# A change to a kernel

A Trainium2 kernel in raw Bass. Each change is traced through the code before it is run; then its result is given, and at the end why.

## The inputs

From the reference program:

~~~python
kernel_name = 'mk_gnn_preln_d1_gnn_r8_6d8190'
_drawn_inputs = setup_inputs
def setup_inputs(seed: int=0):
    np.random.seed(seed)
    _w = jnp.asarray
    def _rec_inputs():
        import jax
        import jax.numpy as jnp
        _gk = jax.random.key(seed)
        x = -0.0006008 + 1.001 * jax.random.normal(jax.random.fold_in(_gk, 1), (6250, 256), jnp.float32)
        _s = jax.random.randint(jax.random.fold_in(_gk, 2), (50000,), 0, 6250, jnp.int32)
        _d = jax.random.randint(jax.random.fold_in(_gk, 3), (50000,), 0, 6250, jnp.int32)
        _loop = jnp.arange(6250, dtype=jnp.int32)
        src = jnp.concatenate([_s, _d, _loop])
        dst = jnp.concatenate([_d, _s, _loop])
        _o = jnp.argsort(dst, stable=True)
        src = src[_o]
        dst = dst[_o]
        edge_attr_256 = -0.000128692 + 0.999872 * jax.random.normal(jax.random.fold_in(_gk, 12), (106250, 256), jnp.float32)
        return (x, src, dst, edge_attr_256)
    x, src, dst, edge_attr_256 = _rec_inputs()
    def _L0_gnn_setup():
        import jax, jax.numpy as jnp
        import numpy as np
        N_NODES = 1250
        N_EDGES = 20000
        D_IN = 256
        D_EDGE = 256
        D_HID = 256
        D_OUT = 256
        key = jax.random.key(seed)
        ks = jax.random.split(key, 12)
        s = 1.0 / np.sqrt(D_IN)
        se = 1.0 / np.sqrt(D_EDGE)
        sh = 1.0 / np.sqrt(D_HID)
        return {'nfeat': jax.random.normal(ks[0], (N_NODES, D_IN), dtype=jnp.float32), 'efeat': jax.random.normal(ks[1], (N_EDGES, D_EDGE), dtype=jnp.float32), 'src': jax.random.randint(ks[2], (N_EDGES,), 0, N_NODES, dtype=jnp.int32), 'dst': jax.random.randint(ks[3], (N_EDGES,), 0, N_NODES, dtype=jnp.int32), 'Wq': jax.random.uniform(ks[4], (D_IN, D_HID), jnp.float32, -s, s), 'bq': jax.random.uniform(ks[5], (D_HID,), jnp.float32, -s, s), 'Wk': jax.random.uniform(ks[6], (D_IN, D_HID), jnp.float32, -s, s), 'bk': jax.random.uniform(ks[7], (D_HID,), jnp.float32, -s, s), 'We': jax.random.uniform(ks[8], (D_EDGE, D_HID), jnp.float32, -se, se), 'be': jax.random.uniform(ks[9], (D_HID,), jnp.float32, -se, se), 'Wr': jax.random.uniform(ks[10], (D_HID, D_OUT), jnp.float32, -sh, sh), 'br': jax.random.uniform(ks[11], (D_OUT,), jnp.float32, -sh, sh)}
    _L0_gnn_all = _L0_gnn_setup()
    _L0_gnn_in = {k: v for k, v in _L0_gnn_all.items() if k in ('Wq', 'bq', 'Wk', 'bk', 'We', 'be', 'Wr', 'br')}
    del _L0_gnn_all
    return {'x': x, 'src': src, 'dst': dst, 'edge_attr_256': edge_attr_256, 'L0_gnn_Wq': _L0_gnn_in['Wq'], 'L0_gnn_bq': _L0_gnn_in['bq'], 'L0_gnn_Wk': _L0_gnn_in['Wk'], 'L0_gnn_bk': _L0_gnn_in['bk'], 'L0_gnn_We': _L0_gnn_in['We'], 'L0_gnn_be': _L0_gnn_in['be'], 'L0_gnn_Wr': _L0_gnn_in['Wr'], 'L0_gnn_br': _L0_gnn_in['br']}
def setup_inputs(seed=0):
    import zlib
    import numpy as np
    out = dict(_drawn_inputs(seed))
    spreads = {}
    factors = {'L0_gnn_br': 6.673}
    for name, (base, spread) in spreads.items():
        noise = np.random.default_rng([zlib.crc32(name.encode()), seed]).standard_normal(out[name].shape)
        drawn = base * np.exp(spread * noise) if base else spread * noise
        out[name] = jnp.asarray(drawn.astype(out[name].dtype))
    for name, factor in factors.items():
        out[name] = (out[name] * factor).astype(out[name].dtype)
    return out
~~~

## The kernel

This version passes the check below. Parts that the changes do not touch are left out, as marked.

~~~python
import numpy as np
import concourse.bass as bass
from concourse import mybir
from contextlib import ExitStack
LANES = 128
NODES = 6250
EDGES = 106250
D = 256
HALVES = D // LANES
BLOCKS = 52
ROWS = BLOCKS * LANES
TILES = 4
GROUP = TILES * LANES
GROUPS = -(-EDGES // GROUP)
UNROLL = 4
BODIES = GROUPS // UNROLL
CHUNKS = 2
GPART = GROUPS // CHUNKS
WIN = 48
PASSES = -(-NODES // WIN)
NO_NODE = -1
EPS = 1e-5
NODE_BLOCKS = 50
NODE_PAIRS = NODE_BLOCKS // 2
FIRST_PAIRS = 2
PAIR_ORDER = tuple(range(FIRST_PAIRS, NODE_PAIRS)) + tuple(range(FIRST_PAIRS))
BLOCK_ORDER = tuple(2 * v + i for v in PAIR_ORDER for i in range(2))
EDGE_PAIRS = TILES // 2
ALL_PAIRS = NODE_PAIRS + EDGE_PAIRS
ALL_BLOCKS = 2 * ALL_PAIRS
NORM_PARTS = ((0, 4), (4, 8), (8, 16), (16, 28), (28, 40), (40, NODE_BLOCKS), (NODE_BLOCKS, ALL_BLOCKS))
NODE_PARTS = len(NORM_PARTS) - 1
FIRST_PAIR = tuple(a // 2 for a, _ in NORM_PARTS)
NRING = 4
FIRST_Q = NRING
Q_BODIES = NODE_BLOCKS - FIRST_Q
Q_SPAN = 2 * LANES - WIN
CLEARS = 10
BR_LO = 32
STATS_AHEAD = 8
STATS_OF_PAIR = (4, 4) + (3,) * 8 + (4, 3, 3)
VECTOR_CLEARS = 7
POOL_FROM = 5
VECTOR_PAIRS = range(14, 20)
ROOT_STEPS = (None, 1, 3, 7, 13, 16, None)
INVERSE_STEPS = (None, 1, 4, 8, 14, 17, None)
LEAD = 2
WARM_TURNS = 40
WARM_BETWEEN = 8
WARM_LAST = 20
EMPTY_BLOCK = -(-NODES // LANES)
EMPTY_STEP = PAIR_ORDER.index(EMPTY_BLOCK // 2)
FIRST_IDX = UNROLL
STATIC_BODIES = BODIES - 2
OUT_LAG = 6
OUT_BODIES = BODIES - OUT_LAG
TAIL = tuple(range(OUT_BODIES, -(-NODES // LANES)))
OUT_SPAN = (OUT_LAG - 2) * LANES
LAST_TILES = -(-EDGES // LANES) - (GROUPS - 1) * TILES
# ... lines 60 to 65 left out
def gnn_program(nc, x, dst_groups, dst_lanes, src_lanes, edges, Wq, bq, Wk, bk, We, be, Wr, br, out):
    F32, F32R = mybir.dt.float32, mybir.dt.float32r
    I32, I16, U32 = mybir.dt.int32, mybir.dt.int16, mybir.dt.uint32
    ALU, ACT, AX = mybir.AluOpType, mybir.ActivationFunctionType, mybir.AxisListType
    k_table = nc.dram_tensor("k_table", (EMPTY_BLOCK * LANES, D), F32, kind="Internal").ap()
    q_table = nc.dram_tensor("q_table", (2, NODE_BLOCKS * LANES, D), F32R, kind="Internal").ap()
    rel_table = nc.dram_tensor("rel_table", (GROUPS, GROUP), I16, kind="Internal").ap()
    range_table = nc.dram_tensor("range_table", (2, GROUPS), F32, kind="Internal").ap()
# ... lines 74 to 78 left out
    with ctx:
        def sb(name, shape, dt):
            return ctx.enter_context(nc.sbuf_tensor(name, shape, dt))
        def pb(name, shape):
            return ctx.enter_context(nc.psum_tensor(name, shape, F32))
        def sem(name):
            return ctx.enter_context(nc.semaphore(name))
# ... lines 86 to 103 left out
        before = sb("before", [LANES, 1], F32)
# ... lines 105 to 124 left out
        def norm_of(a, part):
            return a[:, NORM_PARTS[part][0]:NORM_PARTS[part][1]]
        def at(a, k):
            return a[:, k:k + 1]
# ... lines 129 to 133 left out
        edge_hi = sb("edge_hi", [LANES, 2, HALVES, GROUP], F32R)
        edge_lo = sb("edge_lo", [LANES, 2, HALVES, GROUP], F32R)
        k_rows = sb("k_rows", [LANES, 4, TILES, D], F32)
        idx = sb("idx", [LANES, 4, TILES], I32)
        q_win = sb("q_win", [2 * WIN + 2, 4, D], F32R)
        rel_row = sb("rel_row", [2 * WIN, 4, GROUP], I16)
        pick = sb("pick", [2 * WIN + 2, 2, GROUP], F32R)
        send = sb("send", [LANES, 2, TILES, WIN], F32R)
        pre = sb("pre", [LANES, 2, TILES * D], F32)
        m_hi = sb("m_hi", [LANES, 2, TILES * D], F32R)
        m_lo = sb("m_lo", [LANES, 2, TILES * D], F32R)
        x_edge = edge[:, UNROLL - 1].rearrange("p h e -> p (h e)").rearrange("p (t d) -> p t d", d=D)
        x_all = ft[:].rearrange("p h r -> p (h r)").rearrange("p (b d) -> p b d", d=D)
        out_x = pre[:, 0].rearrange("p (s d) -> p s d", d=D)
        result = pre[:, 1].rearrange("p (s d) -> p s d", d=D)
        k_out = k_rows[:, 0:2].rearrange("p s t d -> p (s t d)").rearrange("p (v n) -> p v n", n=2 * D)
        q_parts = m_hi[:].rearrange("p s (b d) -> p b s d", d=D)
        dst_g = pre[0:GPART, 0, :].bitcast(I32).rearrange("p (c e) -> p c e", c=CHUNKS)
        w_raw = k_rows[:, 2].rearrange("p t d -> p (t d)").rearrange("p (h n) -> p h n", h=HALVES)
        we_raw = k_rows[:, 3, 0:HALVES]
        wr_raw = k_rows[:, 3, HALVES:2 * HALVES]
        sum_rows = sb("sum_rows", [LANES, 2, D], F32)
        bias_raw = sb("bias_raw", [1, 3, D], F32)
        br_raw = sum_rows[:, 0, :]
        xq, hq = hn[:, 0, :], hn[:, 1, :]
        q_next = hn[:, 2:4, :].bitcast(F32R)
        def pair_ring(own, more):
            own = own[:].rearrange("p (a b) d -> p a (b d)", a=2)
            more = more.rearrange("p (a n) -> p a n", a=2)
            return (own[:, 0], own[:, 1], more[:, 0], more[:, 1])
# ... lines 164 to 168 left out
        p_sum = pb("p_sum", [LANES, 2, 512])
# ... lines 170 to 245 left out
        s_pre = sem("pre_ready")
        s_mhi = sem("m_hi_ready")
        s_mlo = sem("m_lo_ready")
        s_sum = sem("sum_done")
        s_part = sem("part_ready")
        s_turn = sem("part_transposed")
# ... lines 252 to 263 left out
        def after(eng, semaphore, n):
            if isinstance(n, int) and n < 0:
                return
            eng.wait_ge(semaphore, n + 1)
        def k_stored(eng, i):
            if i < 0:
                return
            eng.wait_ge(s_kstore[i % NRING], 16 * (i // NRING + 1 + (1 if i == NODE_PAIRS - 1 else 0)))
        def one_block(blocks, b):
            if isinstance(b, int):
                return blocks[b]
            return blocks[bass.ds(b, 1)].rearrange("a p d -> (a p) d")
        def one(t, b):
            return t[:, bass.ds(b, 1), :].rearrange("p b d -> p (b d)")
        def visit(it, u):
            body, slot = it + u // UNROLL, u % UNROLL
            return body, slot, body * UNROLL + slot, body // BODIES, body % BODIES
        def window_start(eng, w, ps):
            if isinstance(ps, int) and ps == 0:
                return w
            return nc.s_assert_within(eng.snap(w + ps * WIN), 0, NODE_BLOCKS * LANES - WIN, skip_runtime_bounds_check_because=(
                "either there is one pass, or the window table is all zeros"))
        def passes_of(eng):
            eng.wait_ge(s_tab, 1)
            return eng.value_load(more_passes[0:1, 0:1], min_val=0, max_val=PASSES - 1) * BODIES + BODIES
        def pairs_of_passes(eng):
            eng.wait_ge(s_tab, 1)
            return eng.value_load(more_passes[0:1, 0:1], min_val=0, max_val=PASSES - 1) * (BODIES // 2) + BODIES // 2
        SPAN_STEPS = 2 * CHUNKS + 10
        PREP_STEPS = SPAN_STEPS + 4 + CHUNKS + 2
        def out_block(it):
            return (it + OUT_BODIES) % BODIES
# ... lines 296 to 299 left out
        def clear(eng, ops, c):
            eng.wait_ge(s_hn0, (ready_at[c] + 1) // 2)
            eng.wait_ge(s_hn1, ready_at[c] // 2)
            ops.memset(x_all[:, clear_blocks[c], :], 0.0).then_inc(s_cleared, 1)
        def k_place(i, j):
            if i == NODE_PAIRS - 1 and j == 1:
                return p_turn[:, 1, 0:D]
            return p_sum[:, i % 2, j * D:(j + 1) * D]
        def x_rows(k):
            return x_all[:, BLOCK_ORDER[k], :] if k < NODE_BLOCKS else x_edge[:, k - NODE_BLOCKS, :]
        block = ctx.enter_context(nc.Block())
        @block.sync
        def _(sp):
            def load_x(c):
                first, end = NORM_PARTS[c]
                for b0, b1 in ((first + FIRST_Q, min(end + FIRST_Q, NODE_BLOCKS)), (0, end - Q_BODIES)):
                    if b0 < b1:
                        sp.dma_start(x_all[:, b0:b1, :], x_blocks[b0:b1].rearrange("b p d -> p b d"))\
                            .then_inc(s_x[c], 16)
            def load_weight(w_ap, dst, loaded):
                sp.dma_start(dst, w_ap.rearrange("(h p) n -> p h n", p=LANES)).then_inc(loaded, 16)
# ... lines 321 to 327 left out
            def store_k(i):
                v = PAIR_ORDER[i]
                if i == EMPTY_STEP:
                    after(sp, s_kcopy, 2 * i + 1)
                    sp.dma_start(k_blocks[2 * v], k_out[:, i % NRING, 0:D]).then_inc(s_kstore[i % NRING], 16)
                else:
                    after(sp, s_kcopy, 2 * i + 1)
                    sp.dma_start(k_blocks[2 * v:2 * v + 2].rearrange("b p d -> p b d"),
                                 k_out[:, i % NRING, :].rearrange("p (b d) -> p b d", d=D))\
                        .then_inc(s_kstore[i % NRING], 16)
            def store_first_q(v):
                after(sp, s_qhi, 2 * v + 1)
                after(sp, s_qlo, 2 * v + 1)
                for b in (2 * v, 2 * v + 1):
                    sp.dma_start(q_blocks[:, b].rearrange("s p d -> p s d").bitcast(F32),
                                 q_parts[:, b].bitcast(F32)).then_inc(s_qfirst[v], 16)
            def load_edge(it, u):
                body, slot, n, _, gb = visit(it, u)
                after(sp, s_elo, n - 4)
                g = gb * UNROLL + slot
                src = edges[g] if isinstance(g, int) else edges[bass.ds(g, 1)].rearrange("a p h e -> (a p) h e")
                sp.dma_start(edge[:, slot], src).then_inc(s_edge[slot], 16)
# ... lines 350 to 386 left out
            def load_row(it, u):
                body, slot, n, _, gb = visit(it, u)
                after(sp, s_pick, n - 4)
                g = gb * UNROLL + slot
                sp.dma_start(rel_row[:, slot, :], rel_table[bass.ds(g, 1), :].to_broadcast([2 * WIN, GROUP]))\
                    .then_inc(s_row[slot], 16)
            def load_window(it, u):
                body, slot, n, ps, gb = visit(it, u)
                g = gb * UNROLL + slot
                w = sp.value_load(win_tab[0:1, bass.ds(g, 1)], min_val=0, max_val=NODES - WIN)
                w0 = window_start(sp, w, ps)
                after(sp, s_prod, n - 4)
                for s in range(2):
                    sp.dma_start(q_win[s * WIN:(s + 1) * WIN, slot, :].bitcast(F32),
                                 q_table[s, bass.ds(w0, WIN), :].bitcast(F32)).then_inc(s_win[slot], 16)
            def load_next_x(it):
                source = one_block(x_blocks, it + FIRST_Q)
                after(sp, s_hq, it - 1)
                sp.dma_start(xq, source).then_inc(s_xq, 16)
            def store_next_q(it):
                if isinstance(it, int):
                    target = q_blocks[:, it + FIRST_Q].rearrange("s p d -> p s d")
                else:
                    target = q_blocks[:, bass.ds(it + FIRST_Q, 1)].rearrange("s a p d -> (a p) s d")
                after(sp, s_qnhi, it)
                after(sp, s_qnlo, it)
                sp.dma_start(target.bitcast(F32), q_next.bitcast(F32)).then_inc(s_qnext, 16)
# ... lines 414 to 429 left out
            def load_out_x(it):
                source = one_block(x_blocks, out_block(it))
                after(sp, s_fin, it - 1)
                sp.dma_start(out_x[:, 0, :], source).then_inc(s_xo, 16)
            def store_out(it):
                target = one_block(out_blocks, out_block(it))
                after(sp, s_fin, it)
                sp.dma_start(target, result[:, 0, :]).then_inc(s_out, 16)
# ... lines 438 to 454 left out
            def later_loads(it):
                for u in range(UNROLL):
                    load_edge(it, u)
                    load_row(it, u)
                    load_window(it, u)
                    if u == 3:
                        store_out(it - 2)
                        load_out_x(it - 1)
# ... lines 463 to 480 left out
        def _(pool):
            linked = [0]
            def link(ins):
                linked[0] += 1
                ins.then_inc(s_norm, 1)
                pool.wait_ge(s_norm, linked[0])
            nc.gpsimd.memset(ident[:], 0.0).then_inc(s_zero, 1)
# ... lines 488 to 496 left out
            def mean(part):
                blocks = slice(*NORM_PARTS[part])
                m = norm_of(minus_mean, part)
                pool.wait_ge(s_stats, NORM_PARTS[part][1])
                link(nc.gpsimd.tensor_tensor(m, stats[:, blocks, 1], stats[:, blocks, 4], ALU.add))
                nc.gpsimd.tensor_scalar(m, m, -0.5, None, ALU.mult).then_inc(s_mean, 1)
            def variance(part):
                blocks = slice(*NORM_PARTS[part])
                d, v = (norm_of(a, part) for a in (diff, var))
                link(nc.gpsimd.tensor_tensor(d, stats[:, blocks, 1], stats[:, blocks, 4], ALU.subtract))
                link(nc.gpsimd.tensor_tensor(d, d, d, ALU.mult))
                link(nc.gpsimd.tensor_scalar(d, d, D / 4.0, None, ALU.mult))
                link(nc.gpsimd.tensor_tensor(v, stats[:, blocks, 2], stats[:, blocks, 5], ALU.add))
                link(nc.gpsimd.tensor_tensor(v, d, v, ALU.add))
                nc.gpsimd.tensor_scalar(v, v, 1.0 / D, EPS, ALU.mult, ALU.add).then_inc(s_var, 1)
            def refine(part):
                d, v, r = (norm_of(a, part) for a in (diff, var, rstd))
                pool.wait_ge(s_var, part + 1)
                pool.wait_ge(s_inv, part + 1)
                link(nc.gpsimd.tensor_tensor(d, r, r, ALU.mult))
                link(nc.gpsimd.tensor_tensor(d, d, v, ALU.mult))
                link(nc.gpsimd.tensor_scalar(d, d, -0.5, 1.5, ALU.mult, ALU.add))
                nc.gpsimd.tensor_tensor(r, r, d, ALU.mult).then_inc(s_rstd, 1)
            def later_constants():
                nc.gpsimd.memset(bias_lanes[:].bitcast(F32), 0.0).then_inc(s_blank, 1)
                nc.gpsimd.memset(br_rows[:].bitcast(F32), 0.0).then_inc(s_blank, 1)
                pool.wait_ge(s_blank, 2)
                for row in (0, BR_LO):
                    nc.gpsimd.memset(bias_lanes[row:row + 1, :].bitcast(F32), 1.0).then_inc(s_blank, 1)
                    pool.wait_ge(s_blank, 3 if row == 0 else 4)
                nc.gpsimd.iota(body_base[:], pattern=[[LANES, BODIES], [0, UNROLL]], base=0, channel_multiplier=0,
                               allow_small_or_imprecise_dtypes=True).then_inc(s_later, 1)
            def pool_centre(i):
                k = 2 * i
                pool.wait_ge(s_mean, max(p for p, f in enumerate(FIRST_PAIR) if f <= i) + 1)
                if i in (POOL_FROM, VECTOR_PAIRS.stop):
                    pool.wait_ge(s_hn0, i)
                after(pool, s_hT, i - 2)
                nc.gpsimd.tensor_scalar(hn[:, k % NRING, :], x_rows(k), at(minus_mean, k), 0.0,
                                        ALU.add, ALU.max).then_inc(s_hn0, 1)
            for part in range(3):
                mean(part)
# ... lines 539 to 541 left out
            pool_clears = clears[:CLEARS - VECTOR_CLEARS]
            def gather_x(tiles):
                if tiles[0] == 0:
                    pool.wait_ge(s_src, 16)
                for j in tiles:
                    nc.gpsimd.indirect_dma_start(
                        out=x_edge[:, j, :], out_offset=None, in_=x,
                        in_offset=bass.IndirectOffsetOnAxis(ap=src_idx[:, 0, j:j + 1], axis=0),
                        engine_sem=s_wrote,
                    ).then_inc(s_xedge, 16)
# ... lines 552 to 590 left out
            for v in range(NODE_PAIRS - NRING, NODE_PAIRS):
                k_stored(pool, v)
            def gather(it, u, tiles=TILES):
                _, slot, n, _, _ = visit(it, u)
                first = isinstance(n, int) and n < FIRST_IDX
# ... lines 596 to 626 left out
        def _(act):
            def deviation(part):
                act.wait_ge(s_var, part + 1)
                nc.scalar.activation(norm_of(root, part), norm_of(var, part), ACT.Sqrt).then_inc(s_root, 1)
# ... lines 631 to 633 left out
            act.wait_ge(s_wk, 16)
            nc.scalar.activation(w_hi[:, :, 0:D], w_raw[:, :, 0:D], ACT.Copy).then_inc(s_wsplit, 1)
            def centre(i, j):
                k = 2 * i + j
                act.wait_ge(s_mean, max(p for p, f in enumerate(FIRST_PAIR) if f <= i) + 1)
                after(act, s_hT, i - 2)
                nc.scalar.activation(hn[:, k % NRING, :], x_rows(k), ACT.Relu,
                                     bias=at(minus_mean, k)).then_inc((s_hn0, s_hn1)[j], 1)
            def h_hi(i):
                after(act, s_hT, i)
                after(act, s_kp, i - NRING)
                nc.scalar.activation(pair_hi[i % NRING], p_turn[:, i % 2, :], ACT.Copy).then_inc(s_hhi, 1)
            def copy_k(i):
                act.wait_ge(s_rstd, max(p for p, f in enumerate(FIRST_PAIR) if f <= i) + 1)
# ... lines 648 to 653 left out
                if i == EMPTY_STEP:
                    nc.scalar.activation(k_out[:, i % NRING, 0:D], p_sum[:, i % 2, 0:D],
                                         ACT.Copy, scale=at(rstd, 2 * i)).then_inc(s_kcopy, 2)
                    return
                for j in range(2):
# ... lines 659 to 662 left out
                    nc.scalar.activation(target, k_place(i, j),
                                         ACT.Copy, scale=at(rstd, 2 * i + j)).then_inc(s_kcopy, 1)
                    if i == NODE_PAIRS - 1:
                        after(act, s_kcopy, 2 * i + j)
                        act.dma_start(k_blocks[2 * PAIR_ORDER[i] + j], k_out[:, i % NRING, j * D:(j + 1) * D])\
                            .then_inc(s_kstore[i % NRING], 16)
            def first_q_high(v):
                after(act, s_qp, v)
                for j in range(2):
                    nc.scalar.activation(q_parts[:, 2 * v + j, 0], p_first[:, v, j], ACT.Copy,
                                         scale=at(rstd, BLOCK_ORDER.index(2 * v + j))).then_inc(s_qhi, 1)
            def copy_idx(it, u):
                _, slot, n, _, gb = visit(it, u)
                nc.scalar.copy(idx[:, slot, :], src_idx[:, bass.ds(gb * UNROLL + slot, 1), :]
                               .rearrange("p a t -> p (a t)")).then_inc(s_idx, 1)
            def edge_high(it, u):
                body, slot, n, _, _ = visit(it, u)
                act.wait_ge(s_edge[slot], 16 * (body + 1))
                after(act, s_prod, n - 2)
                nc.scalar.activation(edge_hi[:, slot % 2], edge[:, slot], ACT.Copy).then_inc(s_ehi, 1)
            for i in range(2):
                for j in range(2):
                    centre(i, j)
            deviation(0)
            for i in range(NODE_PAIRS):
# ... lines 688 to 696 left out
                if i == 9:
                    act.wait_ge(s_wload, 16 * 4)
                    nc.scalar.activation(w_hi[:, :, D:2 * D], w_raw[:, :, D:2 * D], ACT.Copy).then_inc(s_wsplit, 1)
                if i == 14:
                    act.wait_ge(s_eload, 16 * 2)
                    nc.scalar.activation(we_hi[:], we_raw[:], ACT.Copy).then_inc(s_esplit, 1)
                if i == 19:
                    nc.scalar.activation(wr_hi[:], wr_raw[:], ACT.Copy).then_inc(s_rsplit, 1)
                if i == 20:
                    act.wait_ge(s_bias, 2)
                    nc.scalar.activation(bq_hi[:], bias_raw[:, 0, :], ACT.Copy).then_inc(s_bhi, 1)
            copy_k(NODE_PAIRS - 2)
            for i in range(NODE_PAIRS, ALL_PAIRS):
# ... lines 710 to 716 left out
            def make_pick(it, u):
                body, slot, n, ps, _ = visit(it, u)
                act.wait_ge(s_row[slot], 16 * (body + 1))
                after(act, s_pick, n - 1)
                if not isinstance(it, int):
                    act.sem_inc(s_go_act, 1)
                nc.scalar.activation(gap[:], rel_row[:, slot, :], ACT.Abs, scale=-1.0,
                                     bias=lane_node[:, bass.ds(ps, 1)]).then_inc(s_gap, 1)
                after(act, s_gap, n)
                nc.scalar.activation(pick[0:2 * WIN, slot % 2, :], gap[:], ACT.Relu, bias=1.0, scale=-1.0)\
                    .then_inc(s_pick, 1)
            def message_high(it, u, tiles=TILES):
                _, slot, n, _, _ = visit(it, u)
                cols = slice(0, tiles * D)
                after(act, s_pre, n)
                nc.scalar.activation(m_hi[:, slot % 2, cols], p_edge[:, slot % 2, cols], ACT.Relu).then_inc(s_mhi, 1)
            def take_sum(it, u):
                _, slot, n, _, _ = visit(it, u)
                after(act, s_sum, n)
                after(act, s_turn, n - 2)
                nc.scalar.activation(sum_rows[0:WIN, slot % 2, :], p_sum[0:WIN, 0, 0:D], ACT.Copy)\
                    .then_inc(s_part, 1)
            def ft_high(it):
                block_cols = bass.ds(out_block(it) * LANES, LANES)
                after(act, s_ft, it * UNROLL - 2)
                after(act, s_outp, it - 1)
                if not isinstance(it, int):
                    act.sem_inc(s_go_act, 1)
                nc.scalar.activation(hT_hi[:, 0, :].rearrange("p (h n) -> p h n", h=HALVES),
                                     ft[:, :, block_cols], ACT.Copy).then_inc(s_fhi, 1)
            def next_h(it):
                after(act, s_hqT, it - 1)
                act.wait_ge(s_xq, (it + 1) * 16)
                if not isinstance(it, int):
                    act.sem_inc(s_go_act, 1)
                nc.scalar.activation(hq, xq, ACT.Relu, bias=shift[:, bass.ds(it, 1)],
                                     scale=rstd[:, bass.ds(it, 1)]).then_inc(s_hq, 1)
            def next_h_high(it):
                after(act, s_hqT, it)
                after(act, s_qnp, it - 1)
                nc.scalar.activation(hT_hi[:, 1, :], p_next, ACT.Copy).then_inc(s_hqhi, 1)
            def next_q_high(it):
                after(act, s_qnp, it)
                if not (isinstance(it, int) and it == 0):
                    act.wait_ge(s_qnext, it * 16)
                nc.scalar.activation(q_next[:, 0, :], p_next, ACT.Copy).then_inc(s_qnhi, 1)
            def steps(it, first=False, q=False):
                for u in range(UNROLL):
                    if not first:
                        copy_idx(it, u + 3)
                    edge_high(it, u + 2)
                    if u == 0 and q:
                        next_h(it)
                    if u == 1 and q:
                        next_h_high(it)
                    if u == 3 and q:
                        next_q_high(it)
                    message_high(it, u)
                    make_pick(it, u + 2)
                    if not (first and u < 1):
                        take_sum(it, u - 1)
                    if u == 1:
                        ft_high(it)
            edge_high(0, 0)
            for i in range(NODE_PAIRS, ALL_PAIRS):
                copy_k(i)
            edge_high(0, 1)
            for u in range(2):
                make_pick(0, u)
            act.wait_ge(s_brload, 16 * 2)
            act.wait_ge(s_blank, 4)
            nc.scalar.activation(br_rows[0:1, :], br_raw[0:1, :], ACT.Copy).then_inc(s_bhi, 1)
            nc.scalar.activation(br_high[BR_LO:BR_LO + 1, :], br_raw[BR_LO:BR_LO + 1, :], ACT.Copy).then_inc(s_bhi, 1)
            act.wait_ge(s_shift, 1)
            act.wait_ge(s_src, 16)
# ... lines 792 to 799 left out
            def tail_high(t):
                b = TAIL[t]
                nc.scalar.activation(hT_hi[:, 1 + t, :].rearrange("p (h n) -> p h n", h=HALVES),
                                     ft[:, :, b * LANES:(b + 1) * LANES], ACT.Copy).then_inc(s_fhi, 1)
            def last_steps(it):
                copy_idx(it, 3)
                edge_high(it, 2)
                message_high(it, 0)
                make_pick(it, 2)
                take_sum(it, -1)
                edge_high(it, 3)
                message_high(it, 1)
                make_pick(it, 3)
                take_sum(it, 0)
                ft_high(it)
                message_high(it, 2)
                act.wait_ge(s_ft, it * UNROLL)
                act.sem_inc(s_go_act, 1)
                tail_high(0)
                take_sum(it, 1)
                message_high(it, 3, LAST_TILES)
                take_sum(it, 2)
                take_sum(it, 3)
                act.wait_ge(s_ft, it * UNROLL + UNROLL)
                act.sem_inc(s_go_act, 1)
                for t in range(1, len(TAIL)):
                    tail_high(t)
            last_steps(bodies - 1)
        @block.vector
        def _(dve):
            linked = [0]
            def link(ins):
                linked[0] += 1
                ins.then_inc(s_prep, 1)
                dve.wait_ge(s_prep, linked[0])
            def row_statistics(k):
                for c, (first, end) in enumerate(NORM_PARTS):
                    if k == first:
                        if c == NODE_PARTS:
                            dve.wait_ge(s_xedge, 16 * TILES)
                        else:
                            dve.wait_ge(s_x[c], 16 if end <= Q_BODIES else 32)
                nc.vector.bn_stats(stats[:, k, :], x_rows(k)).then_inc(s_stats, 1)
            def stats_done(i):
                return STATS_AHEAD + sum(STATS_OF_PAIR[:i])
            def inverse(part):
                dve.wait_ge(s_root, part + 1)
                nc.vector.reciprocal(norm_of(rstd, part), norm_of(root, part)).then_inc(s_inv, 1)
            def vector_centre(i):
                k = 2 * i
                dve.wait_ge(s_mean, max(p for p, f in enumerate(FIRST_PAIR) if f <= i) + 1)
                if i == VECTOR_PAIRS.start:
                    dve.wait_ge(s_nought, 1)
                    dve.wait_ge(s_hn0, i)
                after(dve, s_hT, i - 2)
                nc.vector.scalar_tensor_tensor(hn[:, k % NRING, :], x_rows(k), at(minus_mean, k),
                                               nought[:].to_broadcast([LANES, D]), ALU.add, ALU.max).then_inc(s_hn0, 1)
            def h_lo(i):
                after(dve, s_hhi, i)
                after(dve, s_kp, i - NRING)
                nc.vector.tensor_tensor(pair_lo[i % NRING], p_turn[:, i % 2, :], pair_hi[i % NRING].bitcast(F32),
                                        ALU.subtract).then_inc(s_hlo, 1)
            def first_q_low(v):
                for j in range(2):
                    after(dve, s_qhi, 2 * v + j)
                    nc.vector.scalar_tensor_tensor(q_parts[:, 2 * v + j, 1], p_first[:, v, j],
                                                   at(rstd, BLOCK_ORDER.index(2 * v + j)),
                                                   q_parts[:, 2 * v + j, 0].bitcast(F32), ALU.mult, ALU.subtract)\
                        .then_inc(s_qlo, 1)
            def widest_span():
                dve.wait_ge(s_later, 2)
                dve.wait_ge(s_ranges, 16)
                link(nc.vector.tensor_tensor(spans[:], ranges[:, 1, :], ranges[:, 0, :], ALU.subtract))
                link(nc.vector.tensor_reduce(span[:], spans[:], axis=AX.X, op=ALU.max))
                link(nc.vector.scalar_tensor_tensor(ahead[:], ranges[:, 0, :], float(NODES - WIN), body_base[:],
                                                    ALU.min, ALU.subtract))
            def order_of_windows():
                link(nc.vector.tensor_reduce(behind[:], ahead[:], axis=AX.X, op=ALU.min))
                link(nc.vector.tensor_reduce(before[:], ahead[:], axis=AX.X, op=ALU.max))
                link(nc.vector.tensor_scalar(in_order[:], behind[:], float(-OUT_SPAN), None, ALU.is_ge))
                link(nc.vector.tensor_scalar(before[:], before[:], float(Q_SPAN), None, ALU.is_le))
                link(nc.vector.tensor_tensor(in_order[:], in_order[:], before[:], ALU.mult))
                link(nc.vector.tensor_scalar(narrow[:], span[:], float(WIN - 1), None, ALU.is_le))
                link(nc.vector.tensor_tensor(narrow[:], narrow[:], in_order[:], ALU.mult))
            def window_starts():
                for starts in (win_f, win_tab):
                    nc.vector.scalar_tensor_tensor(starts[:], ranges[:, 0, :], float(NODES - WIN),
                                                   narrow[:].to_broadcast([LANES, GROUPS]),
                                                   ALU.min, ALU.mult).then_inc(s_prep, 1)
                nc.vector.scalar_tensor_tensor(win_g[:], low_g[:], float(NODES - WIN),
                                               narrow[0:GPART, :].to_broadcast([GPART, CHUNKS]),
                                               ALU.min, ALU.mult).then_inc(s_prep, 1)
                nc.vector.tensor_scalar(more_passes[:], narrow[:], float(1 - PASSES), float(PASSES - 1),
                                        ALU.mult, ALU.add).then_inc(s_prep, 1)
                nc.vector.tensor_scalar(lane_wrap[:], lane_id[:], float(WIN), float(WIN), ALU.is_ge, ALU.mult)\
                    .then_inc(s_prep, 1)
            def group_nodes(c):
                dve.wait_ge(s_prep, SPAN_STEPS + 5)
                nc.vector.tensor_tensor(rel_g[:, c, :], dst_g[:, c, :], win_g[:, c:c + 1].to_broadcast([GPART, GROUP]),
                                        ALU.subtract).then_inc(s_prep, 1)
            def window_table():
                nc.vector.tensor_tensor(lane_node[:], lane_raw[:], lane_wrap[:].to_broadcast([2 * WIN, PASSES]),
                                        ALU.subtract).then_inc(s_prep, 1)
                dve.wait_ge(s_prep, PREP_STEPS)
                dve.sem_inc(s_tab, 1)
            nc.vector.memset(nought[:], 0.0).then_inc(s_nought, 1)
            nc.vector.memset(sum_rows[:], 0.0).then_inc(s_blank_sums, 1)
            nc.vector.memset(pick[2 * WIN:2 * WIN + 2, :, :].bitcast(F32), 1.0).then_inc(s_pick1, 1)
            for k in range(NORM_PARTS[0][1]):
# ... lines 909 to 964 left out
            def edge_low(it, u):
                body, slot, n, _, _ = visit(it, u)
                after(dve, s_ehi, n)
                nc.vector.tensor_tensor(edge_lo[:, slot % 2], edge[:, slot], edge_hi[:, slot % 2].bitcast(F32),
                                        ALU.subtract).then_inc(s_elo, 1)
            def make_send(it, u):
                body, slot, n, ps, gb = visit(it, u)
                after(dve, s_sum, n - 2)
                rel = rel_idx[:, bass.ds(gb * UNROLL + slot, 1), :].rearrange("p a t -> p (a t)")
                nc.vector.tensor_tensor(
                    send[:, slot % 2], rel.unsqueeze(2).to_broadcast([LANES, TILES, WIN]),
                    window_cols[:, bass.ds(ps * WIN, WIN)].unsqueeze(1).to_broadcast([LANES, TILES, WIN]),
                    ALU.is_equal).then_inc(s_send, 1)
            def add_rows(it, u, last=False):
                body, slot, n, _, _ = visit(it, u)
                tiles = LAST_TILES if last and u == UNROLL - 1 else TILES
                cols = slice(0, tiles * D)
                if not (last and u + LEAD >= UNROLL):
                    dve.wait_ge(s_wrote, TILES * (n + LEAD))
                after(dve, s_prod, n)
                if isinstance(n, int) and n == 0:
                    after(dve, s_kcopy, ALL_BLOCKS - 1)
                else:
                    dve.wait_ge(s_rows[slot], 16 * TILES * (body if slot > 0 else body - 1) + 16 * tiles)
                nc.vector.tensor_tensor(p_edge[:, slot % 2, cols], p_edge[:, slot % 2, cols],
                                        k_rows[:, slot].rearrange("p t d -> p (t d)")[:, cols], ALU.add)\
                    .then_inc(s_pre, 1)
            def message_low(it, u, tiles=TILES):
                _, slot, n, _, _ = visit(it, u)
                cols = slice(0, tiles * D)
                after(dve, s_mhi, n)
                nc.vector.scalar_tensor_tensor(m_lo[:, slot % 2, cols], p_edge[:, slot % 2, cols], 0.0,
                                               m_hi[:, slot % 2, cols].bitcast(F32), ALU.max, ALU.subtract)\
                    .then_inc(s_mlo, 1)
            def window_of(it, u):
                _, slot, _, ps, gb = visit(it, u)
                w = dve.value_load(win_tab[0:1, bass.ds(gb * UNROLL + slot, 1)], min_val=0, max_val=NODES - WIN)
                return window_start(dve, w, ps)
            def add_sum(it, u, w0):
                _, slot, n, _, _ = visit(it, u)
                after(dve, s_turn, n)
                window = ft[:, :, bass.ds(w0, WIN)]
                turned = p_turn[:, 0, 0:D].rearrange("p (h n) -> p h n", h=HALVES)[:, :, 0:WIN]
                nc.vector.tensor_tensor(window, window, turned, ALU.add).then_inc(s_ft, 1)
            def ft_low(it):
                block_cols = bass.ds(out_block(it) * LANES, LANES)
                after(dve, s_ft, it * UNROLL - 1)
                after(dve, s_outp, it - 1)
                nc.vector.tensor_tensor(hT_lo[:, 0, :].rearrange("p (h n) -> p h n", h=HALVES),
                                        ft[:, :, block_cols],
                                        hT_hi[:, 0, :].bitcast(F32).rearrange("p (h n) -> p h n", h=HALVES),
                                        ALU.subtract).then_inc(s_flo, 1)
            def finish(it):
                after(dve, s_outp, it)
                dve.wait_ge(s_xo, (it + 1) * 16)
                if not (isinstance(it, int) and it == 0):
                    dve.wait_ge(s_out, it * 16)
                nc.vector.tensor_tensor(result[:, 0, :], p_res, out_x[:, 0, :], ALU.add).then_inc(s_fin, 1)
            def next_h_low(it):
                after(dve, s_hqhi, it)
                after(dve, s_qnp, it - 1)
                nc.vector.tensor_tensor(hT_lo[:, 1, :], p_next, hT_hi[:, 1, :].bitcast(F32), ALU.subtract)\
                    .then_inc(s_hqlo, 1)
            def next_q_low(it):
                after(dve, s_qnhi, it)
                nc.vector.tensor_tensor(q_next[:, 1, :], p_next, q_next[:, 0, :].bitcast(F32), ALU.subtract)\
                    .then_inc(s_qnlo, 1)
            def steps(it, first=False, q=False):
                for u in range(UNROLL):
                    if not (first and u < 3):
                        w0 = window_of(it, u - 3)
                    if u == 2:
                        after(dve, s_fhi, it)
                    if u == 3:
                        after(dve, s_flo, it)
                    add_rows(it, u)
                    make_send(it, u)
                    if not (first and u < 3):
                        add_sum(it, u - 3, w0)
                    edge_low(it, u + 2)
                    message_low(it, u)
                    if u == 1 and q:
                        next_h_low(it)
                    if u == 3 and q:
                        next_q_low(it)
# ... lines 1050 to 1058 left out
            nc.vector.tensor_tensor(rel_idx[:], dst_idx[:], win_f[:].unsqueeze(2).to_broadcast(
                [LANES, GROUPS, TILES]), ALU.subtract).then_inc(s_prep, 1)
            for u in range(2):
                edge_low(0, u)
# ... lines 1063 to 1075 left out
            def tail_low(t):
                b = TAIL[t]
                dve.wait_ge(s_fhi, bodies + t + 1)
                nc.vector.tensor_tensor(hT_lo[:, 1 + t, :].rearrange("p (h n) -> p h n", h=HALVES),
                                        ft[:, :, b * LANES:(b + 1) * LANES],
                                        hT_hi[:, 1 + t, :].bitcast(F32).rearrange("p (h n) -> p h n", h=HALVES),
                                        ALU.subtract).then_inc(s_flo, 1)
            def last_steps(it):
                for u in range(3):
                    w0 = window_of(it, u - 3)
                    if u == 2:
                        after(dve, s_fhi, it)
                    add_rows(it, u, True)
                    make_send(it, u)
                    add_sum(it, u - 3, w0)
                    if u < 2:
                        edge_low(it, u + 2)
                        message_low(it, u)
                finish(it - 1)
                ft_low(it)
                w0 = window_of(it, 0)
                add_rows(it, 3, True)
                after(dve, s_flo, it)
                dve.wait_ge(s_fhi, it + 2)
                add_sum(it, 0, w0)
                message_low(it, 2)
                add_sum(it, 1, window_of(it, 1))
                make_send(it, 3)
                message_low(it, 3, LAST_TILES)
                add_sum(it, 2, window_of(it, 2))
                finish(it)
                tail_low(0)
                w0 = window_of(it, 3)
                after(dve, s_flo, it + 1)
                add_sum(it, 3, w0)
                for t in range(1, len(TAIL)):
                    tail_low(t)
            last_steps(bodies - 1)
            dve.wait_ge(s_xtail, 16 * len(TAIL))
            for t, b in enumerate(TAIL):
                dve.wait_ge(s_outp, bodies + t + 1)
                nc.vector.tensor_tensor(result[:, 1 + t, :], p_tail[:, t, 0:D], out_x[:, 1 + t, :], ALU.add)\
                    .then_inc(s_fin, 1)
        @block.tensor
        def _(pe):
            def split_product(target, a_hi, a_lo, b_hi, b_lo, start=True, stop=True):
                for h in range(HALVES):
                    for n, (a, b) in enumerate(((a_hi, b_hi), (a_hi, b_lo), (a_lo, b_hi))):
                        ins = nc.tensor.matmul(target, a(h), b[:, h, :], start=(start and h == 0 and n == 0),
                                               stop=(stop and h == HALVES - 1 and n == 2))
                return ins
            wk_hi, wk_lo = w_hi[:, :, 0:D], w_lo[:, :, 0:D]
            wq_hi, wq_lo = w_hi[:, :, D:2 * D], w_lo[:, :, D:2 * D]
            def turned(t, u):
                return lambda h: t[:, u, h * LANES:(h + 1) * LANES]
            def turned_pair(ring, i, j):
                return lambda h: ring[i % NRING][:, j * D + h * LANES:j * D + (h + 1) * LANES]
            def turn_h(i):
                after(pe, s_hn0, i)
                after(pe, s_hn1, i)
                after(pe, s_hlo, i - 2)
                for j in range(2):
                    for h in range(HALVES):
                        ins = nc.tensor.transpose(p_turn[:, i % 2, j * D + h * LANES:j * D + (h + 1) * LANES],
                                                  hn[:, (2 * i + j) % NRING, h * LANES:(h + 1) * LANES], ident[:])
                ins.then_inc(s_hT, 1)
            def k_product(i):
                after(pe, s_hhi, i)
                after(pe, s_hlo, i)
                after(pe, s_kcopy, 2 * (i - 2) + 1)
                for j in range(1 if i == EMPTY_STEP else 2):
                    ins = split_product(k_place(i, j), turned_pair(pair_hi, i, j),
                                        turned_pair(pair_lo, i, j), wk_hi, wk_lo)
                    if i == NODE_PAIRS - 1 and j == 0:
                        ins.then_inc(s_kp, 1)
                ins.then_inc(s_kp, 1)
            def first_q_product(v):
                i = PAIR_ORDER.index(v)
                for j in range(2):
                    ins = split_product(p_first[:, v, j], turned_pair(pair_hi, i, j), turned_pair(pair_lo, i, j),
                                        wq_hi, wq_lo)
                ins.then_inc(s_qp, 1)
            pe.wait_ge(s_const, 3)
            def turn_ident(times, bank=p_edge):
                for _ in range(times):
                    nc.tensor.transpose(bank[:, 0, 0:LANES], ident[:], ident[:])
# ... lines 1162 to 1178 left out
            turn_ident(WARM_LAST, p_turn)
            def edge_product(it, u, tiles=TILES):
                body, slot, n, _, _ = visit(it, u)
                if isinstance(n, int) and n < 2:
# ... lines 1183 to 1186 left out
                for j in range(tiles):
# ... lines 1188 to 1191 left out
                    ins = nc.tensor.matmul(target, pick[:, slot % 2, tile], q_win[:, slot, :],
                                           start=False, stop=True)
                ins.then_inc(s_prod, 1)
            def turn_part(it, u):
                _, slot, n, _, _ = visit(it, u)
                after(pe, s_part, n)
                after(pe, s_ft, n - 1)
                for h in range(HALVES):
                    ins = nc.tensor.transpose(p_turn[:, 0, h * LANES:(h + 1) * LANES],
                                              sum_rows[:, slot % 2, h * LANES:(h + 1) * LANES], ident[:])
                ins.then_inc(s_turn, 1)
            def window_sum(it, u, tiles=TILES):
                _, slot, n, _, _ = visit(it, u)
                after(pe, s_mlo, n)
                after(pe, s_part, n - 1)
                for j in range(tiles):
                    for m in (m_hi, m_lo):
                        ins = nc.tensor.matmul(p_sum[0:WIN, 0, 0:D], send[:, slot % 2, j, :],
                                               m[:, slot % 2, j * D:(j + 1) * D],
                                               start=(j == 0 and m is m_hi), stop=(j == tiles - 1 and m is m_lo))
                ins.then_inc(s_sum, 1)
            def out_product(target, u):
                nc.tensor.matmul(target, bias_lanes[:], br_rows[:], start=True, stop=False)
                return split_product(target, turned(hT_hi, u), turned(hT_lo, u), wr_hi, wr_lo, start=False)
            def turn_next_h(it):
                after(pe, s_hq, it)
                after(pe, s_qnlo, it - 1)
                for h in range(HALVES):
                    ins = nc.tensor.transpose(p_next[:, h * LANES:(h + 1) * LANES], hq[:, h * LANES:(h + 1) * LANES],
                                              ident[:])
                ins.then_inc(s_hqT, 1)
            def next_q_product(it):
                after(pe, s_hqhi, it)
                after(pe, s_hqlo, it)
                split_product(p_next, turned(hT_hi, 1), turned(hT_lo, 1), wq_hi, wq_lo).then_inc(s_qnp, 1)
            def emit(it):
                after(pe, s_fhi, it)
                after(pe, s_flo, it)
                after(pe, s_fin, it - 1)
                out_product(p_res, 0).then_inc(s_outp, 1)
            def steps(it, first=False, q=False):
                for u in range(UNROLL):
                    edge_product(it, u + 1)
# ... lines 1235 to 1261 left out
            def tail_product(t):
                pe.wait_ge(s_flo, bodies + t + 1)
                out_product(p_tail[:, t, 0:D], 1 + t).then_inc(s_outp, 1)
# ... lines 1265 to 1284 left out
def kernel(x, src, dst, edge_attr_256, L0_gnn_Wq, L0_gnn_bq, L0_gnn_Wk, L0_gnn_bk, L0_gnn_We, L0_gnn_be,
# ... lines 1286 to 1309 left out
    args = [nc.dram_tensor(name, a.shape, mybir.dt.from_np(a.dtype), kind="ExternalInput").ap()
            for name, a in arrays.items()]
    out = nc.dram_tensor("out_rows", (ROWS, D), mybir.dt.float32, kind="ExternalOutput").ap()
# ... lines 1313 to 1316 left out
~~~

## The check

Each version is built for the chip and then run in the instruction-level simulator with its race detector on. The run must end, and the outputs must be finite and agree with the reference within bounds. A version can fail by a data race, a semaphore race, a deadlock, NaN or inf, wrong values, a read of memory that it has not written, or a refusal by the build. The simulator fills memory that was never written with NaN and refuses most reads of bytes that still belong to an earlier tile.

## Change 1, to the kernel above

~~~diff
--- before.py
+++ after.py
@@ -140,14 +140,14 @@
         pick = sb("pick", [2 * WIN + 2, 2, GROUP], F32R)
         send = sb("send", [LANES, 2, TILES, WIN], F32R)
         pre = sb("pre", [LANES, 2, TILES * D], F32)
-        m_hi = sb("m_hi", [LANES, 2, TILES * D], F32R)
-        m_lo = sb("m_lo", [LANES, 2, TILES * D], F32R)
+        m_parts = sb("m_parts", [LANES, 2, 2, TILES * D], F32R)
+        m_hi, m_lo = m_parts[:, :, 0, :], m_parts[:, :, 1, :]
         x_edge = edge[:, UNROLL - 1].rearrange("p h e -> p (h e)").rearrange("p (t d) -> p t d", d=D)
         x_all = ft[:].rearrange("p h r -> p (h r)").rearrange("p (b d) -> p b d", d=D)
         out_x = pre[:, 0].rearrange("p (s d) -> p s d", d=D)
         result = pre[:, 1].rearrange("p (s d) -> p s d", d=D)
         k_out = k_rows[:, 0:2].rearrange("p s t d -> p (s t d)").rearrange("p (v n) -> p v n", n=2 * D)
-        q_parts = m_hi[:].rearrange("p s (b d) -> p b s d", d=D)
+        q_parts = m_hi.rearrange("p s (b d) -> p b s d", d=D)
         dst_g = pre[0:GPART, 0, :].bitcast(I32).rearrange("p (c e) -> p c e", c=CHUNKS)
         w_raw = k_rows[:, 2].rearrange("p t d -> p (t d)").rearrange("p (h n) -> p h n", h=HALVES)
         we_raw = k_rows[:, 3, 0:HALVES]
@@ -730,12 +730,6 @@
                 cols = slice(0, tiles * D)
                 after(act, s_pre, n)
                 nc.scalar.activation(m_hi[:, slot % 2, cols], p_edge[:, slot % 2, cols], ACT.Relu).then_inc(s_mhi, 1)
-            def take_sum(it, u):
-                _, slot, n, _, _ = visit(it, u)
-                after(act, s_sum, n)
-                after(act, s_turn, n - 2)
-                nc.scalar.activation(sum_rows[0:WIN, slot % 2, :], p_sum[0:WIN, 0, 0:D], ACT.Copy)\
-                    .then_inc(s_part, 1)
             def ft_high(it):
                 block_cols = bass.ds(out_block(it) * LANES, LANES)
                 after(act, s_ft, it * UNROLL - 2)
@@ -773,8 +767,6 @@
                         next_q_high(it)
                     message_high(it, u)
                     make_pick(it, u + 2)
-                    if not (first and u < 1):
-                        take_sum(it, u - 1)
                     if u == 1:
                         ft_high(it)
             edge_high(0, 0)
@@ -806,20 +798,15 @@
                 edge_high(it, 2)
                 message_high(it, 0)
                 make_pick(it, 2)
-                take_sum(it, -1)
                 edge_high(it, 3)
                 message_high(it, 1)
                 make_pick(it, 3)
-                take_sum(it, 0)
                 ft_high(it)
                 message_high(it, 2)
                 act.wait_ge(s_ft, it * UNROLL)
                 act.sem_inc(s_go_act, 1)
                 tail_high(0)
-                take_sum(it, 1)
                 message_high(it, 3, LAST_TILES)
-                take_sum(it, 2)
-                take_sum(it, 3)
                 act.wait_ge(s_ft, it * UNROLL + UNROLL)
                 act.sem_inc(s_go_act, 1)
                 for t in range(1, len(TAIL)):
@@ -1006,6 +993,11 @@
                 window = ft[:, :, bass.ds(w0, WIN)]
                 turned = p_turn[:, 0, 0:D].rearrange("p (h n) -> p h n", h=HALVES)[:, :, 0:WIN]
                 nc.vector.tensor_tensor(window, window, turned, ALU.add).then_inc(s_ft, 1)
+            def take_sum(it, u):
+                _, slot, n, _, _ = visit(it, u)
+                after(dve, s_sum, n)
+                nc.vector.tensor_reduce(sum_rows[0:WIN, slot % 2, :],
+                                        p_sum[0:WIN, 0, :].rearrange("p (s d) -> p d s", s=2), axis=AX.X, op=ALU.add)                    .then_inc(s_part, 1)
             def ft_low(it):
                 block_cols = bass.ds(out_block(it) * LANES, LANES)
                 after(dve, s_ft, it * UNROLL - 1)
@@ -1037,6 +1029,8 @@
                         after(dve, s_fhi, it)
                     if u == 3:
                         after(dve, s_flo, it)
+                    if not (first and u < 2):
+                        take_sum(it, u - 2)
                     add_rows(it, u)
                     make_send(it, u)
                     if not (first and u < 3):
@@ -1085,6 +1079,7 @@
                     w0 = window_of(it, u - 3)
                     if u == 2:
                         after(dve, s_fhi, it)
+                    take_sum(it, u - 2)
                     add_rows(it, u, True)
                     make_send(it, u)
                     add_sum(it, u - 3, w0)
@@ -1095,6 +1090,7 @@
                 ft_low(it)
                 w0 = window_of(it, 0)
                 add_rows(it, 3, True)
+                take_sum(it, 1)
                 after(dve, s_flo, it)
                 dve.wait_ge(s_fhi, it + 2)
                 add_sum(it, 0, w0)
@@ -1102,10 +1098,13 @@
                 add_sum(it, 1, window_of(it, 1))
                 make_send(it, 3)
                 message_low(it, 3, LAST_TILES)
-                add_sum(it, 2, window_of(it, 2))
+                w0 = window_of(it, 2)
+                take_sum(it, 2)
+                add_sum(it, 2, w0)
                 finish(it)
                 tail_low(0)
                 w0 = window_of(it, 3)
+                take_sum(it, 3)
                 after(dve, s_flo, it + 1)
                 add_sum(it, 3, w0)
                 for t in range(1, len(TAIL)):
@@ -1205,10 +1204,9 @@
                 after(pe, s_mlo, n)
                 after(pe, s_part, n - 1)
                 for j in range(tiles):
-                    for m in (m_hi, m_lo):
-                        ins = nc.tensor.matmul(p_sum[0:WIN, 0, 0:D], send[:, slot % 2, j, :],
-                                               m[:, slot % 2, j * D:(j + 1) * D],
-                                               start=(j == 0 and m is m_hi), stop=(j == tiles - 1 and m is m_lo))
+                    ins = nc.tensor.matmul(p_sum[0:WIN, 0, :].rearrange("p (s d) -> p s d", s=2), send[:, slot % 2, j, :],
+                                           m_parts[:, slot % 2, :, j * D:(j + 1) * D],
+                                           start=(j == 0), stop=(j == tiles - 1))
                 ins.then_inc(s_sum, 1)
             def out_product(target, u):
                 nc.tensor.matmul(target, bias_lanes[:], br_rows[:], start=True, stop=False)
~~~

### Trace

1. The diff, hunk by hunk.
 - `m_hi` and `m_lo`, each `[128, 2, 1024]`, become slices of `m_parts` `[128, 2, 2, 1024]`. `q_parts` is taken from the new `m_hi`.
 - ACT loses `take_sum` with its waits `after(act, s_sum, n)` and `after(act, s_turn, n - 2)`, in `steps` and five times in `last_steps`.
 - DVE gains `take_sum`, a `tensor_reduce` over `p_sum[0:WIN, 0, :]` into `sum_rows`. It runs as `take_sum(it, u - 2)` ahead of `add_rows(it, u)` in `steps` and for u = 0..2 of `last_steps`. After that the order is `add_rows(it, 3, True)` then `take_sum(it, 1)`, `take_sum(it, 2)` before `add_sum(it, 2)`, and `take_sum(it, 3)` after `tail_low(0)`.
 - `window_sum` on PE issues one 512-column matmul per tile instead of two of 256.

2. Storage and shapes. Bytes are unchanged: 2·2·1024 fp32 per partition either way. `m_parts[:, slot % 2, :, j*D:(j+1)*D]` is `[128, 2, 256]` with steps 1024 and 1. The output view is `[48, 2, 256]` over 512 fp32, which is one 2 KiB bank. The Trainium skill's TensorE page gives 128×512 as the moving maximum for all dtypes, so the size is legal. `q_parts` keeps its shape `[128, 4, 2, 256]`, and `m_hi[:, slot % 2, cols]` still selects 1024 columns. Other views of `m_hi` or `m_lo` may stand in left-out lines; plain indexing of them has the same shape.

3. Accumulation. Is one `start` enough for both halves? At j = 0 the matmul covers all 512 columns, so it overwrites the hi half and the lo half together. Tiles 1 to 3 add, and the last group has `LAST_TILES` = 831 − 828 = 3. The reduce view `p (s d) -> p d s` is `[48, 256, 2]`; axis X pairs column d with d + 256, giving sum(hi) + sum(lo) in `[48, 256]`. The value is the intended one, and only one DVE tensor input lies in PSUM.

4. The newly used columns 256..511 of bank 0. `copy_k` reads `p_sum[:, i % 2, ...]` in the preparation phase. `add_rows` for n = 0 has `after(dve, s_kcopy, ALL_BLOCKS - 1)`, and `window_sum(0)` follows through `s_pre`, `s_mhi` and `s_mlo`. That orders it. Whether `p_res` or `p_next` views this bank is in left-out lines.

5. `p_sum` reuse. `window_sum(n)` keeps `after(pe, s_part, n - 1)`, and `s_part` is now raised by the reduce that reads the bank. The bank is free before each new group.

6. `sum_rows` reuse, with the `s_turn` wait gone. `take_sum(n)` sits in DVE step n + 2. In step n + 1 the queue already ran `add_sum(n - 2)`, whose first line is `after(dve, s_turn, n)` with its own n being n − 2. Trips:
 - n = 2 runs at body 1, u = 0, after `add_sum(0, 0)` at u = 3 of body 0.
 - In the last body, `take_sum(it, 1)` follows `add_sum(it, -1)`, `take_sum(it, 2)` follows `add_sum(it, 0)`, and `take_sum(it, 3)` follows `add_sum(it, 1)`.

 Every case has the required turn. `br_raw` also lives in `sum_rows[:, 0, :]`, but ACT reads it before `message_high(0, 0)`, and `take_sum(0, 0)` depends on that through `s_mhi`, `s_mlo` and `s_sum`.

7. What else did the removed ACT wait on `s_sum` protect? `message_high(n)` writes `m_hi[:, slot % 2]`, which `window_sum(n - 2)` reads as moving data on PE. Its only printed wait is `after(act, s_pre, n)`. Before the change, `take_sum(n - 2)` stood ahead of `message_high(n)` on ACT, and its `after(act, s_sum, n - 2)` ordered the overwrite after the read. That order must now arrive through `s_pre`.

8. Steady state. DVE step n runs `take_sum(n - 2)`, with its wait on `s_sum`, and then `add_rows(n)`, which raises `s_pre`. For n = 6 the queue waits for `s_sum` ≥ 5, which is `window_sum(4)`, before `add_rows(6)`; `message_high(6)` then overwrites slot 0 safely. For n = 0 and 1 there is no earlier group. The same holds in `last_steps` for u = 0, 1, 2: `add_rows(it, 2)` follows `take_sum(it, 0)`. The chain closes here.

9. Last body, u = 3. The DVE order is `add_rows(it, 3, True)`, then `take_sum(it, 1)`. So `s_pre` for n = 4·it + 3 rises before DVE waits for `s_sum` of 4·it + 1. With a single pass, it = 51: n = 207, and the missing wait is `s_sum` ≥ 206, that of group 205. DVE waits seen before that `add_rows` reach only `s_sum` of group 204 (`take_sum(it, 0)` and `make_send(it, 2)`), plus `s_prod` of 207 and `s_outp` of it − 1.

10. Can ACT get the order elsewhere before `message_high(it, 3, LAST_TILES)`? Its lines include `edge_high(it, 3)` with `s_prod` of 205, `ft_high(it)` with `s_ft` and `s_outp` of it − 1, `message_high(it, 2)` with `s_pre` of 206, `act.wait_ge(s_ft, it * UNROLL)` meaning `add_sum` of 203, and `tail_high(0)`. None names `s_sum` of 205. The old `take_sum(it, 1)` stood directly ahead of `message_high(it, 3, LAST_TILES)` and was that wait.

11. Does `s_prod` of 207 imply `window_sum(205)` is complete? PE completes matmuls in program order, so the answer depends on whether `edge_product(it, 3)` is issued after it. In PE `steps`, the printed first line of step u is `edge_product(it, u + 1)`; the rest is left out, as is PE `last_steps`. The old ACT rhythm, `take_sum(it, u - 1)` at step u, fits `window_sum(u - 1)` being issued after `edge_product(u + 1)`. That would put `edge_product(it, 3)` before `window_sum(it, 1)`. Then `add_rows(207)` can fire while PE is still reading `m_hi[:, 1]` for group 205, and ACT writes columns 0..767 of the same slot with nothing between them.

12. `m_lo` in the same place: `message_low(it, 3, LAST_TILES)` comes after `take_sum(it, 1)` on DVE, so it is ordered. Only `m_hi` is exposed.

13. Deadlock in the tail? `take_sum(it, 3)` now stands behind `finish(it)`, which waits for `emit(it)`, and behind `tail_low(0)`. If PE issued `turn_part(it, 3)` ahead of `emit(it)`, the two would wait on each other. The old DVE order already put `finish(it)` before `add_sum(it, 3)`, which suggests that emit comes first, but the PE lines are left out. In the loop, `take_sum(n - 2)` needs only `window_sum(n - 2)`, whose `m_lo` was issued two DVE steps earlier; `make_send(n)` already had the same wait.

14. Weighing. Shapes, accumulation, `p_sum` and `sum_rows` hold. The one gap in the printed waits is the overwrite of `m_hi` slot 1 by the last group's `message_high`, against `window_sum(it, 1)`, after the `s_sum` wait left ACT and its replacement landed behind `add_rows(it, 3, True)`. It depends on the PE order inferred in step 11, which fits the pipeline. A tail deadlock is the lesser possibility. The forecast is a data race on SBUF in the last body.

Verdict before the run: it fails with a data race (chance of passing: 20 in 100).

### Result

The version failed with a data race.

~~~text
RaceCondition: Single-core race (core 0)
WRITE(m_parts) without proper synchronization with prior op READ(m_parts) which is PE instruction #8289, but this WRITE is only synchronized with PE instructions through #8288.
Prior Instruction I-21267 :  PE Matmult wait:S[part_ready]>=R[PE_tmp_21198] out=[dt.float32@p_sum_set:[[1024, 48], [1, 512]]] in=[dt.float32r@m_parts_set+2048:[[4096, 128], [1024, 2], [1, 256]], dt.float32r@send_set+192:[[384, 128], [1, 48]]] start_tensor_calc=True stop_tensor_calc=False tile_size=(128, 64) tile_position=(0, 0) 
Current Instruction I-12194 : ACT Activation wait:S[pre_ready]>=R[Activation_tmp_12178] out=[dt.float32r@m_parts_set+2048:[[4096, 128], [1, 768]]] in=[dt.float32@p_edge_set+1024:[[2048, 128], [1, 768]], 0, 1, 0] func=ActivationFunctionType.Relu  update:S[m_hi_ready]++1
~~~

## Trying a fix

Steps 9 to 11 found it: the ACT write of 768 columns at `m_parts_set+2048` is `message_high(it, 3, LAST_TILES)`; PE #8289 is the opening matmul of `window_sum(it, 1)`. `s_pre` must follow that `s_sum`, so `take_sum(it, 1)` belongs ahead of `add_rows(it, 3, True)`, as in `steps`.

~~~diff
--- before.py
+++ after.py
@@ -1090,6 +1090,6 @@
                 ft_low(it)
                 w0 = window_of(it, 0)
+                take_sum(it, 1)
                 add_rows(it, 3, True)
-                take_sum(it, 1)
                 after(dve, s_flo, it)
                 dve.wait_ge(s_fhi, it + 2)
~~~

The reduce waits for group 205's sum before `add_rows` raises `s_pre` for 207, so ACT's overwrite follows every matmul of that group. The inputs of `window_sum(it, 1)` were issued earlier on DVE, and `add_sum(it, -1)` already covers the reuse of `sum_rows`, so no cycle shows. The remaining risk is a deadlock that the race hid, with `take_sum(it, 3)` behind `finish(it)` and left-out PE lines. A pass is the likelier result. Chance of passing: 79 in 100.

The patched version passed the check.

The pass confirms that taking `take_sum(it, 1)` before `add_rows(it, 3, True)` closes the race, and that the race hid no tail deadlock in the simulator; the patched version was not run on a chip. The patch cures the fault and keeps the whole change. It gives up an overlap: `add_rows(it, 3, True)` no longer runs ahead of group 205's sum. By the printed lines, a wait on `s_sum` in ACT, directly before `message_high(it, 3, LAST_TILES)`, would also do.

## Why change 1 failed

A write to `m_hi` must come after the PE reads of the slot's previous group, and `s_pre` carries that order only if DVE, before raising it, has waited for that group's `s_sum` or for a signal ordered after it. Before the change, ACT's own `take_sum(it, 1)`, directly ahead of `message_high(it, 3, LAST_TILES)`, supplied it; the change put that wait on DVE, behind `add_rows(it, 3, True)`, which raises the `s_pre` that ACT waits for. The Trainium skill's architecture page says that engines run in parallel and synchronize only through semaphores. A chip could overwrite `m_hi` before PE reads it and give wrong sums; that is not run.

The trace in hindsight. Steps 9 and 10 decided it, and their conclusions hold. Step 9's list of waits leaves out `s_turn` of group 203, which `add_sum(it, -1)` waits for before that `add_rows`; by the message that wait does not cover the read either. Step 11 inferred the PE order, whose lines are left out, from the old ACT order, and the message agrees with it. Step 13's doubt about a tail deadlock is settled for the simulator: the patched version keeps `take_sum(it, 3)` behind `finish(it)` and `tail_low(0)`, and ends. Steps 2 to 8 are consistent with that pass, including the single 512-column group, the `sum_rows` reuse and the bank's upper half.

To carry over. When a consumer that waits on a semaphore moves to another engine, list which later writes on the old engine relied on that wait, and retrace the new path separately in an epilogue whose order differs from the loop.
